# A change to a kernel

A Trainium2 kernel in Tile. Each change is traced through the code before it is run; then its result is given, and at the end why.

## The inputs

From the reference program:

~~~python
kernel_name = 'mk_conv_seq_d2_conv_nchw512_101b3e'
~~~

The reference program's inputs, by name, type and shape:

~~~text
x: float32 [8, 512, 32, 32]
L0_conv_gn_w: float32 [512]
L0_conv_gn_b: float32 [512]
L0_conv_qkv_w: float32 [1536, 512]
L0_conv_qkv_b: float32 [1536]
L0_conv_proj_w: float32 [512, 512]
L0_conv_proj_b: float32 [512]
L1_conv_wq: float32 [512, 512]
L1_conv_wk: float32 [512, 512]
L1_conv_wv: float32 [512, 512]
L1_conv_wo: float32 [512, 512]
L1_conv_ln_w: float32 [512]
L1_conv_ln_b: float32 [512]
~~~

## The kernel

This version passes the check below.

~~~python
from contextlib import ExitStack
import concourse.bass as bass
import concourse.tile as tile
from concourse import mybir
from concourse.bass import ts
from concourse.masks import make_identity, make_lower_triangular
from concourse._compat import with_exitstack
F32 = mybir.dt.float32
BF16 = mybir.dt.bfloat16
AF = mybir.ActivationFunctionType
ALU = mybir.AluOpType
AX = mybir.AxisListType
PSUM = bass.MemoryType.PSUM
DRAM = bass.MemoryType.DRAM
P = 128
B = 8
C = 512
N = 1024
CT = C // P
NB = N // P
NH = 2
HALF = N // NH
HEADS = 8
HD = 64
NPAIR = HEADS // 2
GROUP = 16
TOP = 256
RT = TOP // P
GN_EPS = 1e-5
LN_EPS = 1e-5
QK_SCALE = HD ** -0.5
SEL_SCALE = C ** -0.5
CLIP = 80.0
XT = 4
ET = mybir.EngineType
ORDERED = {ET.PE, ET.DVE, ET.Activation, ET.Pool}
F32_MAX = 3.4028234663852886e38
SLOT = """
take- sc0+ sc1+ spread inv- empty0 keep1+ fill1 keep0+ sub1 sub0 val6- exp1 sc2+ max1+
exp0 sc3+ sub3 div- empty1 sub7 sub4 fill2 keep2+ max3+ exp3 val0 max2+ val1 exp7 exp4
add1 add3 keep3+ add4 sub5 val3 sc4+ sc5+ empty2 fill3 exp5 val7 add7 empty3 sub2 keep5+
val5 max4+ val4 max5+ sub6 fill4 keep4+ empty4 add5 exp2 sc6+ max6+ exp6 sc7+ add2 keep6+
max7+ add6 keep7+ fill0+ turn+ den neg+ val2
"""
BATCH = """
vkeep6- square1 inv-- put4 put2 holder- add3--- keep1 square2 back4--- att0-- att1-- who-
row6 put1 row0 add4--- row7 keep0 back7--- square0 row3 keep6 attk0-- put0 square3 vo0 row5
vput7- square6 getx- vput4- attk1-- keep3 square7 square5 add7--- vput5- back6--- keep7
finite vo1 attput-- add6--- vput0- vkeep0 keep5 spread1 spread0 selt1- fetch1-- imp1 imp0
count2 fetch0-- put6 selt0- count5 vo3 count7 vkeep1 selk1- selk0- qk1- count6 count3 qk0-
fetch5-- qk2- vput6- vput3- stats0- stats1- vput2- qk3- root0- stats2- root2- fetch2-- norm0-
vkeep3 put5 norm2- vput1- root1- vo4 vkeep4 stats3- fetch3-- norm1- vo2 root3- back0--
fetch6-- fetch4-- norm3- fetch7-- normt1- normt0- count4 vkeep2 add0-- put3 put7 back5--
normt2- normt3- scale2- scale3- row4+ add5-- back1-- scale1- count0 back2-- vo5 scale0-
count1 square4+ keep4+ place score0- score1- clip- back3-- vo6 vkeep5 pick0 add1-- exp- vo7
getv- add2-- pick1 row2+ probt- vkeep7 row1+ probk- keep2+
"""
END = """
vput7-- put2- keep1- add3---- square1- att0--- put1- holder-- inv--- who-- row0- vkeep6--
back4---- square2- row6- attk0--- row3- back7---- add7---- att1--- square0- back6----
add4---- row7- keep0- put4- square6- row5- keep6- keep7- attk1--- vo1- vo0- vput0-- put0-
getx-- square3- square5- add6---- keep3- attput--- square7- fetch1--- keep5- finite- selt1--
spread0- spread1- vkeep1- imp1- vput5-- imp0- put6- selt0-- fetch6--- count5- fetch5---
selk0-- fetch3--- selk1-- vo3- qk0-- count7- vkeep0- count6- count3- qk1-- fetch0--- put5-
qk2-- stats1-- stats0-- root1-- fetch2--- vkeep3- back0--- root0-- vo4- qk3-- stats2--
count2- fetch4--- root2-- norm0-- vput0- norm1-- vkeep4- put3- add0--- stats3-- root3--
normt0-- vo2- vput2-- norm2-- vput4-- vput6-- normt1-- row4 scale1-- norm3-- normt2--
normt3-- vput1-- vkeep2- scale2-- scale0-- square4 keep4 fetch7--- scale3-- count1- vo5-
count0- score1-- back5--- score0-- put7- add5--- clip-- vput3-- vo6- count4- place- vo7-
vkeep5- exp-- pick0- vkeep7- back3--- row1 probt-- vkeep6- back1--- inv-- add1--- probk--
row2 keep1 square2 square1 back2--- getv-- put1 back4--- att0-- add3--- add2--- vput1- keep2
row7 pick1- row0 row3 row6 put4 holder- keep0 square7 square3 back7--- put2 keep7 attk0--
add4--- who- add7--- att1-- row5 getx- square5 vo0 keep3 square0 attk1-- attput-- fetch5--
fetch4-- square6 put0 vput5- vo1 back6--- fetch1-- finite keep6 selt1- selt0- keep5 spread0
vkeep0 spread1 imp0 imp1 selk0- add6--- selk1- vo3 vput7- vput3- count2 vkeep1 fetch2--
count5 fetch0-- fetch3-- fetch7-- put5 count3 qk0- stats0- qk1- root0- count7 qk2- stats1-
norm0- count6 root1- qk3- put3 vkeep3 stats2- stats3- vo2 vo4 put6 root2- root3- back0--
norm3- norm2- norm1- fetch6-- vkeep2 count0 add0-- normt2- back5-- vput4- vput6- vkeep4
normt1- normt3- scale2- vput4 normt0- add5-- scale3- scale1- vo5 scale0- score1- put7 vput2-
count1 count4 place back1-- pick1 score0- back2-- vo6 vkeep5 clip- add2-- pick0 vo7 holder
exp- probt- add1-- vput0 vkeep6 getv- vkeep7 probk- back3-- back4-- who back6-- att1- att0-
inv- back7-- attk0- attk1- vput2 getx add3-- selt0 add4-- attput- selk0 add7-- fetch0-
fetch7- selt1 selk1 vput6 fetch3- qk0 stats0 add6-- qk2 fetch1- qk1 root0 fetch2- stats2
root2 norm2 stats1 root1 qk3 fetch6- norm0 back0- stats3 vput7 norm1 normt1 root3 vput3 norm3
fetch4- vput1 normt2 fetch5- scale2 vput5 back1- normt3 scale3 normt0 scale1 scale0 add0-
add1- getv score0 score1 clip back4- back5- back3- exp back6- probt probk att0 inv att1 attk0
attk1 add4- attput add6- back7- fetch2 fetch3 fetch0 add5- fetch1 fetch4 back2 fetch6 add3-
add2 back2- back6 fetch7 back4 fetch5 add2- add6 add7- back0 back3 add0 add4 add3 back5 add5
back1 back7 add7 add1
"""
def in_order(text):
    steps = []
    for word in text.split():
        name = word.rstrip("+-")
        ahead = word.count("+") - word.count("-")
        kind = name.rstrip("0123456789")
        steps.append((kind, ahead, int(name[len(kind):] or 0)))
    return steps
@with_exitstack
def attention_then_topk_attention(
    ctx: ExitStack,
    tc: tile.TileContext,
    x: bass.AP,
    gn_w: bass.AP,
    gn_b: bass.AP,
    qkv_wT: bass.AP,
    qkv_b: bass.AP,
    v_b: bass.AP,
    proj_wT: bass.AP,
    proj_b: bass.AP,
    wqT: bass.AP,
    wkT: bass.AP,
    wvT: bass.AP,
    woT: bass.AP,
    ln_w: bass.AP,
    ln_b: bass.AP,
    out: bass.AP,
):
    nc = tc.nc
    const = ctx.enter_context(tc.tile_pool(name="const", bufs=1))
    dram = ctx.enter_context(tc.tile_pool(name="dram", bufs=1, space=DRAM))
    x1_dram = [dram.tile([P, CT, N], F32, tag=f"x1d{b}", name=f"x1d{b}") for b in range(B)]
    ident = const.tile([P, P], F32, tag="ident", name="ident")
    make_identity(nc, ident)
    def vector_of(src, cols, name):
        t = const.tile([P, cols], F32, tag=name, name=name)
        nc.scalar.dma_start(t, src)
        return t
    def rsqrt(pool, v, cols, eps, name):
        ve = pool.tile([P, cols], F32, tag="rs_ve", name=f"rs_ve_{name}")
        nc.vector.tensor_scalar_add(ve, v, eps)
        y = pool.tile([P, cols], F32, tag="rs_y", name=f"rs_y_{name}")
        nc.scalar.activation(y, ve, AF.Sqrt)
        nc.vector.reciprocal(y, y)
        t = pool.tile([P, cols], F32, tag="rs_t", name=f"rs_t_{name}")
        nc.vector.tensor_mul(t, y, y)
        nc.vector.tensor_mul(t, t, ve)
        nc.vector.tensor_scalar(t, t, -0.5, 1.5, ALU.mult, ALU.add)
        r = pool.tile([P, cols], F32, tag="rs_r", name=f"rs_r_{name}")
        nc.vector.tensor_mul(r, y, t)
        return r
    xp = ctx.enter_context(tc.tile_pool(name="xp", bufs=1))
    wide = ctx.enter_context(tc.tile_pool(name="wide", bufs=1))
    keep_pool = ctx.enter_context(tc.tile_pool(name="r1", bufs=2))
    x_dram = [dram.tile([N, C], F32, tag=f"sx{b}", name=f"sx{b}") for b in range(B)]
    v_dram = [dram.tile([N, C], F32, tag=f"sv{b}", name=f"sv{b}") for b in range(B)]
    a_dram = [dram.tile([TOP, C], F32, tag=f"sa{b}", name=f"sa{b}") for b in range(B)]
    lw = vector_of(ln_w, CT, "lw")
    lb = vector_of(ln_b, CT, "lb")
    before = const.tile([P, P], F32, tag="before", name="before")
    iota_f = const.tile([P, TOP], F32, tag="iota_f", name="iota_f")
    token = const.tile([P, NB, 2], BF16, tag="token", name="token")
    def constants():
        make_lower_triangular(nc, before, val=1.0, diag=False)
        nc.gpsimd.iota(
            iota_f, pattern=[[1, TOP]], base=0, channel_multiplier=0,
            allow_small_or_imprecise_dtypes=True,
        )
        part = const.tile([P, 2, NB], F32, tag="part", name="part")
        nc.gpsimd.iota(
            part[:, 0, :], pattern=[[0, NB]], base=0, channel_multiplier=1,
            allow_small_or_imprecise_dtypes=True,
        )
        nc.gpsimd.iota(
            part[:, 1, :], pattern=[[P, NB]], base=0, channel_multiplier=0,
            allow_small_or_imprecise_dtypes=True,
        )
        nc.vector.tensor_copy(token, part.rearrange("p k a -> p a k"))
    def load_x1(b):
        if b % 2:
            t = pools["x2"].tile([P, CT, N], F32, tag="x2", name=f"x1_{b}")
        else:
            t = xp.tile([P, CT, N], F32, tag="x1", name=f"x1_{b}")
        for c in range(CT):
            nc.sync.dma_start(t[:, c, :], x1_dram[b][:, c, :])
        x1[b] = t
    def load_layer1():
        t = wide.tile([P, CT, 3 * C], F32, tag="w3", name="w1")
        for i, (name, src) in enumerate((("q", wqT), ("k", wkT), ("vo", None))):
            w[name] = t[:, :, ts(i, C)]
        load_x1(0)
        for name, src in (("q", wqT), ("k", wkT)):
            nc.sync.dma_start(w[name], src.rearrange("(k p) o -> p k o", p=P))
    tiles, pools, x1, w = {}, {"r1": keep_pool}, {}, {}
    def bank(key):
        if key not in tiles:
            tiles[key] = pools["g"].tile(
                [P, C], F32, tag="g", name="b_" + "_".join(map(str, key))
            )
        return tiles[key]
    def get(pool, key, shape, tag, bufs, dtype=F32):
        if key not in tiles:
            name = "_".join(map(str, key))
            tiles[key] = pools[pool].tile(shape, dtype, tag=tag, name=name, bufs=bufs)
        return tiles[key]
    def row(b, j):
        pt = bank(("pt", b, j))
        for c in range(CT):
            nc.tensor.transpose(pt[:, ts(c, P)], x1[b][:, c, ts(j, P)], ident)
    def square(b, j):
        norm = get("r1", ("norm", b), [P, NB], "norm", 2)
        sq = keep_pool.tile([P, C], F32, tag="sq", name=f"sq_{b}_{j}", bufs=1)
        nc.scalar.activation(sq, tiles["pt", b, j], AF.Square, accum_out=norm[:, j : j + 1])
    def keep_row(b, j):
        nc.scalar.copy(get("r1", ("xT", b, j), [P, C], "xT", XT), tiles["pt", b, j])
    def put(b, j):
        nc.scalar.dma_start(x_dram[b][ts(j, P), :], tiles["xT", b, j])
    def finite(b, _):
        norm = tiles["norm", b]
        fin = keep_pool.tile([P, NB], F32, tag="fin", name=f"fin_{b}")
        nc.vector.tensor_scalar(fin, norm, 0.0, F32_MAX, ALU.max, ALU.min)
        col = get("r1", ("col", b), [P, NB], "col", 2)
        nc.vector.scalar_tensor_tensor(col, norm, F32_MAX, fin, ALU.is_le, ALU.mult)
    def spread_row(b, j):
        pi = bank(("pi", b, j))
        for i in range(NB // 2):
            nb = j * (NB // 2) + i
            nc.tensor.transpose(
                pi[:, ts(i, P)], tiles["col", b][:, nb : nb + 1].broadcast_to([P, P]), ident
            )
    def imp(b, j):
        t = get("rp", ("imp", b), [P, N], "imp", 1)
        nc.scalar.copy(t[:, ts(j, HALF)], tiles["pi", b, j])
    def count(b, j):
        cnt = get("r1", ("count", b), [P, 3, NB], "count", 2)
        imps = tiles["imp", b]
        mine = tiles["col", b][:, j : j + 1]
        lo, hi = j * P, (j + 1) * P
        junk = tiles.get("junk")
        if junk is None:
            junk = pools["rp"].tile([P, N], F32, tag="junk", name=f"junk_{b}_{j}", bufs=1)
        if lo:
            nc.vector.tensor_scalar(
                junk[:, :lo], imps[:, :lo], mine, None, ALU.is_ge, ALU.add,
                accum_out=cnt[:, 0, j : j + 1],
            )
        else:
            nc.vector.memset(cnt[:, 0, 0:1], 0.0)
        nc.vector.tensor_scalar(
            junk[:, lo:], imps[:, lo:], mine, None, ALU.is_gt, ALU.add,
            accum_out=cnt[:, 1, j : j + 1],
        )
        nc.vector.scalar_tensor_tensor(
            junk[:, lo:hi], imps[:, lo:hi], mine, before, ALU.is_equal, ALU.mult,
            accum_out=cnt[:, 2, j : j + 1],
        )
    def vo(b, j):
        pv = bank(("pv", b, j))
        for k in range(CT):
            nc.tensor.matmul(
                pv, x1[b][:, k, ts(j, P)], w["vo"][:, k, :],
                start=(k == 0), stop=(k == CT - 1),
            )
    def vkeep(b, j):
        if ("V", b) not in tiles:
            if b % 3:
                tiles["V", b] = pools["up"].tile([P, NB, C], F32, tag=f"V{b % 3}", name=f"V_{b}")
            else:
                tiles["V", b] = xp.tile([P, CT, N], F32, tag="x0", name=f"V_{b}").rearrange(
                    "p c (a n) -> p (c a) n", n=C
                )
        V = tiles["V", b]
        nc.scalar.copy(V[:, j, :], tiles["pv", b, j])
    def vput(b, j):
        nc.scalar.dma_start(v_dram[b][ts(j, P), :], tiles["V", b][:, j, :])
    def place(b, _):
        cnt = tiles["count", b]
        t = get("rp", ("place", b), [P, NB], "place", 2)
        nc.vector.tensor_add(t, cnt[:, 0, :], cnt[:, 1, :])
        nc.vector.tensor_add(t, t, cnt[:, 2, :])
        nc.vector.tensor_copy(get("rp", ("at", b), [P, NB], "at", 4, mybir.dt.uint32), t)
    def pick(b, j):
        for i in range(NB // 2):
            nb = j * (NB // 2) + i
            t = get("rp", ("pick", b, nb), [P, TOP], "pick", NB, BF16)
            nc.vector.tensor_scalar(
                t, iota_f, tiles["place", b][:, nb : nb + 1], None, ALU.is_equal
            )
    def holder(b, _):
        pn = bank(("pn", b))
        for rb in range(RT):
            for nb in range(NB):
                nc.tensor.matmul(
                    pn[:, ts(rb, 2)], tiles["pick", b, nb][:, ts(rb, P)], token[:, nb, :],
                    start=(nb == 0), stop=(nb == NB - 1),
                )
    def who(b, _):
        f = pools["rp"].tile([P, RT], F32, tag="who", name=f"who_{b}")
        pn = tiles["pn", b][:, : 2 * RT].rearrange("p (r k) -> p r k", k=2)
        nc.vector.tensor_reduce(f, pn, AX.X, ALU.add)
        nc.vector.tensor_copy(get("rp", ("who", b), [P, RT], "holder", 2, mybir.dt.uint32), f)
    def gather(name, pool, src):
        def step(b, _):
            t = get(pool, (name, b), [P, RT, C], name, 2)
            for rb in range(RT):
                nc.gpsimd.indirect_dma_start(
                    t[:, rb, :], None, src[b][:, :],
                    bass.IndirectOffsetOnAxis(
                        ap=tiles["who", b][:, rb : rb + 1], axis=0
                    ),
                    bounds_check=N - 1, oob_is_err=False,
                )
        return step
    def selt(b, j):
        pt = bank(("st", b, j)).rearrange("p (a n) -> p a n", n=TOP)
        for a in range(2):
            for rb in range(RT):
                nc.tensor.transpose(
                    pt[:, a, ts(rb, P)], tiles["sel", b][:, rb, ts(2 * j + a, P)], ident
                )
    def selk(b, j):
        t = get("mp", ("selT", b), [P, CT, TOP], "selT", 1)
        nc.scalar.copy(
            t[:, 2 * j : 2 * j + 2, :],
            tiles["st", b, j].rearrange("p (a n) -> p a n", n=TOP),
        )
    def qk(b, i):
        which, rb = divmod(i, RT)
        pp = bank(("pp", b, i))
        for k in range(CT):
            nc.tensor.matmul(
                pp, tiles["selT", b][:, k, ts(rb, P)], w["qk"[which]][:, k, :],
                start=(k == 0), stop=(k == CT - 1),
            )
    def stats(b, i):
        bs = pools["mp"].tile([P, 6], F32, tag="bs", name=f"lbs_{b}_{i}", bufs=4)
        nc.vector.bn_stats(bs, tiles["pp", b, i])
        mv = get("mp", ("mv", b, i), [P, 2], "mv", 6)
        nc.vector.bn_aggr(mv, bs)
        nc.vector.tensor_scalar_add(
            get("mp", ("ve", b, i), [P, 1], "ve", 6), mv[:, 1:2], LN_EPS
        )
    def root(b, i):
        nc.scalar.activation(
            get("mp", ("sd", b, i), [P, 1], "sd", 6), tiles["ve", b, i], AF.Sqrt
        )
    def normal(b, i):
        which, rb = divmod(i, RT)
        ve, y = tiles["ve", b, i], tiles["sd", b, i]
        nc.vector.reciprocal(y, y)
        t = pools["mp"].tile([P, 1], F32, tag="nt", name=f"nt_{b}_{i}", bufs=4)
        nc.vector.tensor_mul(t, y, y)
        nc.vector.tensor_mul(t, t, ve)
        nc.vector.tensor_scalar(t, t, -0.5, 1.5, ALU.mult, ALU.add)
        nc.vector.tensor_mul(t, t, y)
        rows_ = get("mp", ("rows", b, which), [P, RT, C], "rows", 2)
        nc.vector.tensor_scalar(
            rows_[:, rb, :], tiles["pp", b, i], tiles["mv", b, i][:, 0:1], t,
            ALU.subtract, ALU.mult,
        )
    def normt(b, i):
        which, c2 = divmod(i, CT // 2)
        pt = bank(("nt", b, i)).rearrange("p (a n) -> p a n", n=TOP)
        for a in range(2):
            for rb in range(RT):
                nc.tensor.transpose(
                    pt[:, a, ts(rb, P)],
                    tiles["rows", b, which][:, rb, ts(2 * c2 + a, P)], ident,
                )
    def scale(b, i):
        which, c2 = divmod(i, CT // 2)
        pt = tiles["nt", b, i].rearrange("p (a n) -> p a n", n=TOP)
        t = get("mp", ("t", b, which), [P, CT, TOP], "t" + "qk"[which], 1)
        for a in range(2):
            c = 2 * c2 + a
            if which == 0:
                nc.scalar.activation(
                    t[:, c, :], pt[:, a, :], AF.Identity,
                    bias=lb[:, c : c + 1], scale=lw[:, c : c + 1],
                )
            else:
                nc.vector.tensor_scalar(
                    t[:, c, :], pt[:, a, :], lw[:, c : c + 1], lb[:, c : c + 1],
                    ALU.mult, ALU.add,
                )
    def score(b, rb):
        if ("sc", b) not in tiles:
            bank(("sc", b))
        psc = tiles["sc", b].rearrange("p (a n) -> p a n", n=TOP)
        for k in range(CT):
            nc.tensor.matmul(
                psc[:, rb, :], tiles["t", b, 0][:, k, ts(rb, P)], tiles["t", b, 1][:, k, :],
                start=(k == 0), stop=(k == CT - 1),
            )
    def clip(b, _):
        psc = tiles["sc", b].rearrange("p (a n) -> p a n", n=TOP)
        fin = pools["mp"].tile([P, RT, TOP], F32, tag="sfin", name=f"sfin_{b}", bufs=1)
        nc.vector.tensor_scalar(fin, psc, 0.0, 0.0, ALU.mult, ALU.is_equal)
        s = get("mp", ("s", b), [P, RT, TOP], "s", 1)
        nc.vector.tensor_scalar(s, psc, SEL_SCALE, CLIP, ALU.mult, ALU.min)
        nc.vector.scalar_tensor_tensor(s, s, -CLIP, fin, ALU.max, ALU.mult)
        nc.vector.tensor_reduce(
            get("mp", ("nm", b), [P, RT], "nm", 2), s, AX.X, ALU.max, negate=True
        )
    def exp(b, _):
        s, den = tiles["s", b], get("mp", ("den", b), [P, RT], "den", 2)
        for rb in range(RT):
            nc.scalar.activation(
                s[:, rb, :], s[:, rb, :], AF.Exp, bias=tiles["nm", b][:, rb : rb + 1],
                accum_out=den[:, rb : rb + 1],
            )
    def inv(b, _):
        nc.vector.reciprocal(tiles["den", b], tiles["den", b])
    def probt(b, _):
        pt = bank(("ppt", b)).rearrange("p (a n) -> p a n", n=TOP)
        for jb in range(RT):
            for rb in range(RT):
                nc.tensor.transpose(
                    pt[:, jb, ts(rb, P)], tiles["s", b][:, rb, ts(jb, P)], ident
                )
    def probk(b, _):
        nc.scalar.copy(
            get("mp", ("sT", b), [P, RT, TOP], "sT", 1),
            tiles["ppt", b].rearrange("p (a n) -> p a n", n=TOP),
        )
    def att(b, rb):
        pa = bank(("pa", b, rb))
        for jb in range(RT):
            nc.tensor.matmul(
                pa, tiles["sT", b][:, jb, ts(rb, P)], tiles["vs", b][:, jb, :],
                start=(jb == 0), stop=(jb == RT - 1),
            )
    def attk(b, rb):
        t = get("mp", ("att", b), [P, RT, C], "att", 1)
        nc.vector.tensor_scalar_mul(
            t[:, rb, :], tiles["pa", b, rb], tiles["den", b][:, rb : rb + 1]
        )
    def attput(b, _):
        nc.sync.dma_start(
            a_dram[b].rearrange("(r p) c -> p r c", p=P), tiles["att", b]
        )
    def fetch(b, j):
        nc.gpsimd.indirect_dma_start(
            tiles["V", b][:, j, :], None, a_dram[b][:, :],
            bass.IndirectOffsetOnAxis(ap=tiles["at", b][:, j : j + 1], axis=0),
            bounds_check=TOP - 1, oob_is_err=False,
        )
    def residual(b, i):
        ct, hf = divmod(i, NH)
        t = get("op", ("y", b, i), [P, HALF], "y", 6)
        nc.sync.dma_start(t, x1_dram[b][:, ct, ts(hf, HALF)])
    def back(b, i):
        ct, hf = divmod(i, NH)
        po = bank(("po", b, i))
        for j in range(HALF // P):
            nc.tensor.transpose(
                po[:, ts(j, P)],
                tiles["V", b][:, hf * (HALF // P) + j, ts(ct, P)], ident,
            )
    def add(b, i):
        ct, hf = divmod(i, NH)
        y = tiles["y", b, i]
        nc.vector.tensor_add(y, tiles["po", b, i], y)
        nc.sync.dma_start(out[b, ts(ct, P), ts(hf, HALF)], y)
    STEPS1 = {
        "row": row, "square": square, "keep": keep_row, "put": put, "finite": finite,
        "spread": spread_row, "imp": imp, "count": count, "vo": vo, "vkeep": vkeep,
        "vput": vput, "place": place, "pick": pick, "holder": holder, "who": who,
        "getx": gather("sel", "mp", x_dram), "getv": gather("vs", "mp", v_dram),
        "selt": selt, "selk": selk, "qk": qk, "stats": stats, "root": root,
        "norm": normal, "normt": normt, "scale": scale, "score": score, "clip": clip,
        "exp": exp, "inv": inv, "probt": probt, "probk": probk, "att": att,
        "attk": attk, "attput": attput, "fetch": fetch, "back": back, "add": add,
    }
    EARLY = {"row", "square", "keep", "put", "finite", "spread", "imp", "count", "vo", "vkeep", "vput"}
    def layer1():
        with ExitStack() as st:
            for name, bufs in (("x2", 1), ("rp", 2), ("up", 1), ("mp", 2), ("op", 3)):
                pools[name] = st.enter_context(tc.tile_pool(name=f"{name}_1", bufs=bufs))
            pools["g"] = st.enter_context(tc.tile_pool(name="ps_g1", bufs=8, space=PSUM))
            order = in_order(BATCH)
            steps = []
            for t in range(-1, B - 2):
                if 0 <= t:
                    steps.append(("load", t + 1, 0))
                steps += [
                    (name, t + ahead, i) for name, ahead, i in order
                    if 0 <= t + ahead and (t + ahead or name not in EARLY)
                ]
            steps.append(("load", B - 1, 0))
            steps += [(name, B - 1 + ahead, i) for name, ahead, i in in_order(END)]
            loads = iter([(b, i) for name, b, i in steps if name == "add"])
            with tc.manual_schedule(engines=ORDERED):
                for _ in range(4):
                    residual(*next(loads))
                for name, b, i in steps:
                    if name == "load":
                        load_x1(b)
                        continue
                    STEPS1[name](b, i)
                    if name == "add":
                        for one in [next(loads, None)]:
                            if one:
                                residual(*one)
    def layer0():
        with ExitStack() as st:
            qp = st.enter_context(tc.tile_pool(name="qp", bufs=2))
            wpool = st.enter_context(tc.tile_pool(name="w0", bufs=1))
            vp = st.enter_context(tc.tile_pool(name="vp", bufs=2))
            op = st.enter_context(tc.tile_pool(name="op0", bufs=NPAIR + 2))
            ep = st.enter_context(tc.tile_pool(name="ep", bufs=14))
            mp = st.enter_context(tc.tile_pool(name="mp0", bufs=1))
            ap = st.enter_context(tc.tile_pool(name="ap", bufs=2))
            rp = st.enter_context(tc.tile_pool(name="rp0", bufs=2))
            sp = st.enter_context(tc.tile_pool(name="sp", bufs=2))
            ps_m = st.enter_context(tc.tile_pool(name="ps_m", bufs=1, space=PSUM))
            ps_s = st.enter_context(tc.tile_pool(name="ps_s", bufs=2, space=PSUM))
            ps_a = st.enter_context(tc.tile_pool(name="ps_a", bufs=1, space=PSUM))
            ps_g = st.enter_context(tc.tile_pool(name="ps_g", bufs=1, space=PSUM))
            def load_x(b):
                t = xp.tile([P, CT, N], F32, tag=f"x{b % 2}", name=f"x_{b}")
                for c in range(CT):
                    nc.sync.dma_start(t[:, c, :], x[b, ts(c, P), :])
                return t
            hs = {0: load_x(0)}
            gw = vector_of(gn_w, CT, "gw")
            gb = vector_of(gn_b, CT, "gb")
            wqkv = wide.tile([P, CT, 3 * C], F32, tag="w3", name="wqkv")
            wsrc = qkv_wT.rearrange("(k p) o -> p k o", p=P)
            for part in range(3):
                nc.sync.dma_start(wqkv[:, :, ts(part, C)], wsrc[:, :, ts(part, C)])
            bqkv = vector_of(qkv_b, 3 * CT, "bqkv")
            wp = wpool.tile([P, CT, C], F32, tag="wp", name="wp")
            nc.sync.dma_start(wp, proj_wT.rearrange("(k p) o -> p k o", p=P))
            bp = vector_of(proj_b, CT, "bp")
            gmat = wpool.tile([P, P], F32, tag="gmat", name="gmat")
            g3 = gmat.rearrange("p (g j) -> p g j", j=GROUP)
            nc.gpsimd.memset(gmat, 1.0 / GROUP)
            nc.gpsimd.affine_select(
                out=g3, in_=g3, compare_op=ALU.is_ge, fill=0.0, base=0,
                pattern=[[-GROUP, P // GROUP], [0, GROUP]], channel_multiplier=1,
            )
            nc.gpsimd.affine_select(
                out=g3, in_=g3, compare_op=ALU.is_ge, fill=0.0, base=GROUP - 1,
                pattern=[[GROUP, P // GROUP], [0, GROUP]], channel_multiplier=-1,
            )
            ones0 = wpool.tile([P, P], F32, tag="ones0", name="ones0")
            nc.gpsimd.memset(ones0, 1.0)
            vs, qs, ks, os = {}, {}, {}, {}
            raw, high, sums, avs, dens, gns, groups, resid = {}, {}, {}, {}, {}, {}, {}, {}
            def norm_stats(b, c):
                if c == 0:
                    gns[b] = sp.tile([P, CT, 2], F32, tag="mv", name=f"mv_{b}")
                bs = sp.tile([P, NH, 6], F32, tag="bs", name=f"bs_{b}_{c}")
                for hf in range(NH):
                    nc.vector.bn_stats(bs[:, hf, :], hs[b][:, c, ts(hf, HALF)])
                nc.vector.bn_aggr(gns[b][:, c, :], bs)
            def norm_mean(b):
                mv = gns[b]
                pm = ps_g.tile([P, HALF], F32, tag="g", name=f"pm_{b}")
                nc.tensor.matmul(pm[:, :CT], gmat, mv[:, :, 0], start=True, stop=True)
                gm = sp.tile([P, CT], F32, tag="gm", name=f"gm_{b}")
                nc.vector.tensor_copy(gm, pm[:, :CT])
                d = sp.tile([P, CT], F32, tag="gd", name=f"gd_{b}")
                nc.vector.tensor_sub(d, mv[:, :, 0], gm)
                nc.vector.tensor_mul(d, d, d)
                nc.vector.tensor_add(d, d, mv[:, :, 1])
                gns[b] = gm, d
            def norm_apply(b):
                xt = hs[b]
                gm, d = gns.pop(b)
                pv = ps_g.tile([P, HALF], F32, tag="g", name=f"pv_{b}")
                nc.tensor.matmul(pv[:, :CT], gmat, d, start=True, stop=True)
                rstd = rsqrt(sp, pv[:, :CT], CT, GN_EPS, f"gn{b}")
                sc = sp.tile([P, CT], F32, tag="gsc", name=f"gsc_{b}")
                nc.vector.tensor_mul(sc, rstd, gw)
                sh = sp.tile([P, CT], F32, tag="gsh", name=f"gsh_{b}")
                nc.vector.tensor_mul(sh, gm, sc)
                nc.vector.tensor_sub(sh, gb, sh)
                for c in range(CT):
                    nc.vector.tensor_scalar(
                        xt[:, c, :], xt[:, c, :], sc[:, c : c + 1], sh[:, c : c + 1],
                        ALU.mult, ALU.add,
                    )
            def project(p, which, hf):
                b, hp = divmod(p, NPAIR)
                all_ = (qs, ks)[which]
                ot = which * CT + hp
                def fill(pq):
                    for k in range(CT):
                        nc.tensor.matmul(
                            pq, wqkv[:, k, ts(ot, P)], hs[b][:, k, ts(hf, HALF)],
                            start=(k == 0), stop=(k == CT - 1),
                        )
                def empty(pq):
                    if hf == 0:
                        all_[p] = qp.tile([P, N], F32, tag="qk"[which], name=f"{'qk'[which]}_{p}")
                    nc.scalar.activation(
                        all_[p][:, ts(hf, HALF)], pq, AF.Identity, bias=bqkv[:, ot : ot + 1],
                    )
                return fill, empty
            def v_tokens(m, part):
                b, hm = divmod(m, NPAIR // 2)
                def fill(pv):
                    for j in range(2):
                        for k in range(CT):
                            nc.tensor.matmul(
                                pv[:, ts(j, 2 * P)], hs[b][:, k, ts(2 * part + j, P)],
                                wqkv[:, k, 2 * C + hm * 2 * P : 2 * C + (hm + 1) * 2 * P],
                                start=(k == 0), stop=(k == CT - 1),
                            )
                def empty(pv):
                    if part == 0:
                        vs[m] = vp.tile([P, NB, 2 * P], F32, tag="v", name=f"v_{m}")
                    nc.scalar.copy(
                        vs[m][:, ts(part, 2), :], pv.rearrange("p (a c) -> p a c", c=2 * P)
                    )
                return fill, empty
            def project_out(b, mt, hf):
                def fill(po):
                    for k in range(CT):
                        nc.tensor.matmul(
                            po, wp[:, k, ts(mt, P)], os[b * NPAIR + k][:, ts(hf, HALF)],
                            start=(k == 0), stop=(k == CT - 1),
                        )
                def empty(po):
                    xr = resid.pop((b, mt, hf))
                    nc.vector.scalar_tensor_tensor(
                        xr, po, pb[:, mt : mt + 1], xr, ALU.add, ALU.add,
                    )
                    nc.sync.dma_start(x1_dram[b][:, mt, ts(hf, HALF)], xr)
                return fill, empty
            def load_residual(b, mt, hf):
                xr = rp.tile([P, HALF], F32, tag="xr", name=f"xr_{b}_{mt}_{hf}")
                nc.sync.dma_start(xr, x[b, ts(mt, P), ts(hf, HALF)])
                resid[b, mt, hf] = xr
            pb = wpool.tile([P, CT], F32, tag="pb", name="pb")
            def bias_out(mt):
                def fill(pt):
                    for k in range(CT):
                        nc.tensor.matmul(
                            pt[:, :1], wp[:, k, ts(mt, P)],
                            bqkv[:, 2 * CT + k : 2 * CT + k + 1],
                            start=(k == 0), stop=(k == CT - 1),
                        )
                def empty(pt):
                    nc.vector.tensor_add(pb[:, mt : mt + 1], pt[:, :1], bp[:, mt : mt + 1])
                return fill, empty
            PAIRS = B * NPAIR
            UNITS = PAIRS * NH
            def side(t):
                todo = []
                p, hf = divmod(t, NH)
                b, at = divmod(t, NPAIR * NH)
                m, part = divmod(t, 2 * NH)
                if hf == 0 and p + 1 < PAIRS:
                    todo += [project(p + 1, 1, h) for h in range(NH)]
                if hf == 1 and p + 2 < PAIRS:
                    todo += [project(p + 2, 0, h) for h in range(NH)]
                if m + 1 < PAIRS // 2:
                    todo.append(v_tokens(m + 1, part))
                if 1 <= at <= CT:
                    if b:
                        todo += [project_out(b - 1, at - 1, h) for h in range(NH)]
                    else:
                        todo.append(bias_out(at - 1))
                if t == UNITS - 3:
                    todo += [turned_values(mt) for mt in range(CT)] + [joint(0)]
                if t == UNITS - 2:
                    todo += [joint(c) for c in range(1, CT)] + [token_rows(j) for j in range(2)]
                if t == UNITS - 1:
                    todo += [token_rows(j) for j in range(2, 7)]
                return todo
            def turned_values(mt):
                def fill(pt):
                    for c in range(CT):
                        nc.tensor.transpose(pt[:, ts(c, P)], pair[:, c, ts(mt, P)], ident)
                def empty(pt):
                    if mt == 0:
                        tiles["wvn"] = vp.tile([P, NB, 2 * P], F32, tag="v", name="wvn").rearrange(
                            "p (m a) c -> p m (a c)", m=CT
                        )
                    nc.scalar.copy(tiles["wvn"][:, mt, :], pt)
                pair = tiles["pair"]
                return fill, empty
            def joint(c):
                def fill(pt):
                    for mt in range(CT):
                        nc.tensor.matmul(
                            pt, tiles["wvn"][:, mt, ts(c, P)], tiles["pair"][:, mt, C:],
                            start=(mt == 0), stop=(mt == CT - 1),
                        )
                def empty(pt):
                    nc.scalar.copy(w["vo"][:, c, :], pt)
                return fill, empty
            def token_rows(j):
                def fill(pt):
                    tiles["pt", 0, j] = pt
                    row(0, j)
                def empty(pt):
                    square(0, j)
                    keep_row(0, j)
                    put(0, j)
                return fill, empty
            def token_values(j):
                def fill(pv):
                    tiles["pv", 0, j] = pv
                    vo(0, j)
                def empty(pv):
                    vkeep(0, j)
                    vput(0, j)
                return fill, empty
            sides, banks = {}, {}
            def fill(t, i):
                if t not in sides:
                    sides[t] = side(t)
                if i < len(sides[t]):
                    banks[t, i] = ps_g.tile([P, HALF], F32, tag="g", name=f"g_{t}_{i}")
                    sides[t][i][0](banks[t, i])
            def empty(t, i):
                if (t, i) in banks:
                    sides[t][i][1](banks.pop((t, i)))
            def scores(t, j):
                p, hf = divmod(t, NH)
                sc = ps_s.tile([P, 2, HALF], F32, tag="s", name=f"sc_{t}_{j}")
                for hh in range(2):
                    r = slice(HD * hh, HD * hh + HD)
                    nc.tensor.matmul(
                        sc[:, hh, :], ks[p][r, ts(j, P)], qs[p][r, ts(hf, HALF)],
                        start=True, stop=True,
                    )
                banks["s", t, j] = sc
                raw[t, j] = ep.tile([P, 2, HALF], F32, tag="e", name=f"e_{t}_{j}")
            def keep(t, j):
                nc.scalar.copy(raw[t, j], banks["s", t, j])
            def highest(t, j):
                if j == 1:
                    high[t] = mp.tile([P, 2, HALF], F32, tag="high", name=f"high_{t}")
                nc.vector.tensor_tensor(
                    high[t], banks["s", t, j], raw[t, 0] if j == 1 else high[t], ALU.max
                )
            def turn(t, _):
                m = high.pop(t).rearrange("p a n -> p (a n)")
                pt = ps_s.tile([P, 2 * HALF // P, P], F32, tag="s", name=f"pt_{t}")
                for i in range(2 * HALF // P):
                    nc.tensor.transpose(pt[:, i, :], m[:, ts(i, P)], ident)
                banks["t", t] = pt
            def negate(t, _):
                nm = sp.tile([P, 2 * HALF // P], F32, tag="nm", name=f"nm_{t}")
                nc.vector.tensor_reduce(nm, banks.pop(("t", t)), AX.X, ALU.max, negate=True)
                high[t] = nm
            def spread(t, _):
                nm = high.pop(t)
                ns = ps_m.tile([P, 2, HALF], F32, tag="m", name=f"ns_{t}")
                flat = ns.rearrange("p a n -> p (a n)")
                for i in range(2 * HALF // P):
                    nc.tensor.transpose(
                        flat[:, ts(i, P)], nm[:, i : i + 1].broadcast_to([P, P]), ident
                    )
                high[t] = ns
            def shift(t, j):
                nc.vector.tensor_tensor(raw[t, j], raw[t, j], high[t], ALU.add)
            def exponential(t, j):
                nc.scalar.activation(raw[t, j], raw[t, j], AF.Exp, scale=QK_SCALE)
            def add(t, j):
                if j == 1:
                    sums[t] = ap.tile([P, 2, HALF], F32, tag="es", name=f"es_{t}", bufs=1)
                nc.gpsimd.tensor_add(sums[t], raw[t, 0] if j == 1 else sums[t], raw[t, j])
            def values(t, j):
                p, hf = divmod(t, NH)
                if j == FIRST:
                    avs[t] = ps_a.tile([P, HALF], F32, tag="av", name=f"av_{t}")
                e = raw[t, j]
                for hh in range(2):
                    nc.tensor.matmul(
                        avs[t][HD * hh : HD * hh + HD, :],
                        vs[p // 2][:, j, (p % 2) * P + HD * hh : (p % 2) * P + HD * hh + HD],
                        e[:, hh, :], start=(j == FIRST), stop=(j == LAST),
                    )
            def total(t, _):
                den = ps_s.tile([P, 2, HALF], F32, tag="s", name=f"den_{t}")
                es = sums.pop(t)
                for hh in range(2):
                    nc.tensor.matmul(
                        den[HD * hh : HD * hh + HD, 0, :], ones0[:, :HD], es[:, hh, :],
                        start=True, stop=True,
                    )
                dens[t] = den
            def take(t, _):
                ri = ap.tile([P, HALF], F32, tag="ri", name=f"ri_{t}")
                nc.scalar.copy(ri, dens[t][:, 0, :])
                dens[t] = ri
            def invert(t, _):
                nc.vector.reciprocal(dens[t], dens[t])
            def divide(t, _):
                p, hf = divmod(t, NH)
                if hf == 0:
                    os[p] = op.tile([P, N], F32, tag="o", name=f"o_{p}")
                nc.vector.tensor_mul(os[p][:, ts(hf, HALF)], avs.pop(t), dens.pop(t))
            STEPS = {
                "sc": scores, "keep": keep, "max": highest, "turn": turn, "neg": negate,
                "spread": spread, "sub": shift, "exp": exponential, "add": add, "val": values,
                "den": total, "take": take, "inv": invert, "div": divide,
                "fill": fill, "empty": empty,
            }
            order = in_order(SLOT)
            by_age = sorted(
                (-ahead, i, j) for i, (name, ahead, j) in enumerate(order) if name == "val"
            )
            FIRST, LAST = by_age[0][2], by_age[-1][2]
            last = []
            def also(step):
                if len(last) % 3 == 2:
                    pt = ps_g.tile([P, HALF], F32, tag="g", name=f"last_{len(last)}")
                else:
                    pt = ps_s.tile([P, 2, HALF], F32, tag="s", name=f"last_{len(last)}")[:, 0, :]
                step[0](pt)
                last.append((step[1], pt))
                if len(last) > 1:
                    last[-2][0](last[-2][1])
            def importance(j):
                def fill(pi):
                    tiles["pi", 0, j] = pi
                    spread_row(0, j)
                return fill, lambda pi: imp(0, j)
            def spare(name):
                return ep.tile([P, 2, HALF], F32, tag="e", name=name).rearrange("p a n -> p (a n)")
            def count_first(j):
                tiles["junk"] = spare(f"junk_{j}")
                count(0, j)
                del tiles["junk"]
            def begin_layer1():
                also(token_rows(7))
                also(token_values(0))
                finite(0, 0)
                also(token_values(1))
                tiles["imp", 0] = spare("imp_0")
                also(importance(0))
                also(importance(1))
                also(token_values(2))
                count_first(0)
                count_first(1)
                total(UNITS - 1, 0)
            def finish():
                outs = [(mt, hf) for hf in range(NH) for mt in range(CT)]
                for i, one in enumerate(outs):
                    load_residual(B - 1, *one)
                    also(project_out(B - 1, *one))
                    if i < 5:
                        also(token_values(3 + i))
                    if i < 6:
                        count_first(2 + i)
                last[-1][0](last[-1][1])
            with tc.manual_schedule(engines=ORDERED):
                for c in range(CT):
                    norm_stats(0, c)
                norm_mean(0)
                norm_apply(0)
                first = [project(0, which, hf) for which in (1, 0) for hf in range(NH)]
                first += [v_tokens(0, part) for part in range(2 * NH)]
                first += [project(1, 0, hf) for hf in range(NH)]
                for i, (begin, end) in enumerate(first):
                    pt = ps_g.tile([P, HALF], F32, tag="g", name=f"first_{i}")
                    begin(pt)
                    end(pt)
                for t in range(-1, UNITS + 1):
                    b, at = divmod(t, NPAIR * NH)
                    norm = 0 <= t and b + 1 < B
                    if norm and at == 0:
                        hs[b + 1] = load_x(b + 1)
                    if b == B - 1 and at == 0:
                        pair = tiles["pair"] = xp.tile([P, CT, N], F32, tag="x0", name="pair")
                        for i, src in enumerate((wvT, woT)):
                            nc.sync.dma_start(
                                pair[:, :, ts(i, C)], src.rearrange("(k p) o -> p k o", p=P)
                            )
                    if t == 2:
                        constants()
                    if t == UNITS - 3:
                        load_layer1()
                    if 0 < b < B and 1 <= at <= CT:
                        for hf in range(NH):
                            load_residual(b - 1, at - 1, hf)
                    for name, ahead, j in order:
                        if 0 <= t + ahead < UNITS and (name, t) != ("den", UNITS - 1):
                            STEPS[name](t + ahead, j)
                        if norm and name == "div" and at < CT:
                            norm_stats(b + 1, at)
                        if norm and at == CT - 1 and (name, j) == ("empty", 1):
                            norm_mean(b + 1)
                        if norm and at == CT - 1 and (name, j) == ("empty", 3):
                            norm_apply(b + 1)
                    if t == UNITS - 1:
                        begin_layer1()
                finish()
    layer0()
    layer1()
def kernel(**inputs):
    import numpy as _np
    import concourse.bacc as _bacc
    import concourse.tile as _tile
    from concourse import mybir as _mybir
    from concourse.bass_utils import run_bass_kernel_spmd as _run
    def whole(a):
        return _np.ascontiguousarray(a)
    def columns(a):
        return whole(_np.reshape(a, (-1, P)).T)
    i = {name: _np.asarray(a) for name, a in inputs.items()}
    laid = {
        "x": whole(i["x"]).reshape(B, C, N),
        "gn_w": columns(i["L0_conv_gn_w"]),
        "gn_b": columns(i["L0_conv_gn_b"]),
        "qkv_wT": whole(i["L0_conv_qkv_w"].T),
        "qkv_b": columns(i["L0_conv_qkv_b"]),
        "v_b": whole(i["L0_conv_qkv_b"][2 * C :]).reshape(1, C),
        "proj_wT": whole(i["L0_conv_proj_w"].T),
        "proj_b": columns(i["L0_conv_proj_b"]),
        "wqT": whole(i["L1_conv_wq"].T),
        "wkT": whole(i["L1_conv_wk"].T),
        "wvT": whole(i["L1_conv_wv"].T),
        "woT": whole(i["L1_conv_wo"].T),
        "ln_w": columns(i["L1_conv_ln_w"]),
        "ln_b": columns(i["L1_conv_ln_b"]),
    }
    nc = _bacc.Bacc("TRN2", target_bir_lowering=False, num_devices=1)
    arrays, args = {}, []
    for name, a in laid.items():
        arrays[f"in_{name}_dram"] = a
        args.append(
            nc.dram_tensor(f"in_{name}_dram", a.shape, _mybir.dt.from_np(a.dtype), kind="ExternalInput").ap()
        )
    args.append(nc.dram_tensor("out_0_dram", (B, C, N), F32, kind="ExternalOutput").ap())
    with _tile.TileContext(nc) as tc:
        attention_then_topk_attention(tc, *args)
    r = _run(nc, [arrays], core_ids=[0])
    return r.results[0]["out_0_dram"].reshape(B, C, 32, 32)
~~~

## The check

Each version is built for the chip and then run in the instruction-level simulator with its race detector on. The run must end, and the outputs must be finite and agree with the reference within bounds. A version can fail by a data race, a semaphore race, a deadlock, NaN or inf, wrong values, a read of memory that it has not written, or a refusal by the build. The simulator fills memory that was never written with NaN and refuses most reads of bytes that still belong to an earlier tile. Tile gives a tile its slot at its first write; tiles of one tag take their slots in the order in which the code first writes them, while other ready work may be reordered; a deadlock over slots is found when the kernel is built. The race detector takes semaphore waits and drains, with what follows from them, as order. Queue order serves between TensorE's matmuls and transposes, except in the row-tile case below; on another engine it does not order a compute instruction's write after an earlier compute instruction's read, whatever the distance. It also counts as data races, when nothing orders them, two engines on one PSUM bank and 32-partition quadrant, reads included; two matmuls from different row tiles of one tiling mode into one bank and quadrant; and two Pool instructions in which different Q7 cores both read or both write the same 16 partitions, the cores being counted from each operand's start partition. A wait on an engine's compute instruction covers its earlier compute instructions. Most reads of SBUF or PSUM bytes last written under another tensor's name are refused, padding included.

## Change 1, to the kernel above

~~~diff
--- before.py
+++ after.py
@@ -620,8 +620,9 @@
                     )
                     nc.sync.dma_start(x1_dram[b][:, mt, ts(hf, HALF)], xr)
                 return fill, empty
-            def load_residual(b, mt, hf):
-                xr = rp.tile([P, HALF], F32, tag="xr", name=f"xr_{b}_{mt}_{hf}")
+            def load_residual(b, mt, hf, xr=None):
+                if xr is None:
+                    xr = rp.tile([P, HALF], F32, tag="xr", name=f"xr_{b}_{mt}_{hf}")
                 nc.sync.dma_start(xr, x[b, ts(mt, P), ts(hf, HALF)])
                 resid[b, mt, hf] = xr
             pb = wpool.tile([P, CT], F32, tag="pb", name="pb")
@@ -654,13 +655,22 @@
                         todo += [project_out(b - 1, at - 1, h) for h in range(NH)]
                     else:
                         todo.append(bias_out(at - 1))
+                if t == UNITS - 4:
+                    held.append(todo.pop())
+                    todo += [turned_values(0), turned_values(1)]
                 if t == UNITS - 3:
-                    todo += [turned_values(mt) for mt in range(CT)] + [joint(0)]
+                    todo += [
+                        held.pop(), turned_values(2), turned_values(3), joint(0), joint(1),
+                    ]
                 if t == UNITS - 2:
-                    todo += [joint(c) for c in range(1, CT)] + [token_rows(j) for j in range(2)]
+                    todo += [
+                        joint(2), joint(3), token_values(0), token_rows(0), token_values(1),
+                    ]
                 if t == UNITS - 1:
-                    todo += [token_rows(j) for j in range(2, 7)]
+                    todo += [token_values(2), token_rows(1)]
+                    todo += [project_out(B - 1, mt, 0) for mt in range(3)]
                 return todo
+            held = []
             def turned_values(mt):
                 def fill(pt):
                     for c in range(CT):
@@ -819,27 +829,32 @@
                 tiles["junk"] = spare(f"junk_{j}")
                 count(0, j)
                 del tiles["junk"]
+            outs = [(CT - 1, 0)] + [(mt, 1) for mt in range(CT)]
             def begin_layer1():
-                also(token_rows(7))
-                also(token_values(0))
+                for one in outs[:2]:
+                    load_residual(B - 1, *one)
+                for one in (
+                    token_rows(2), token_rows(3), token_values(3), token_rows(4), token_rows(5),
+                    token_values(4), token_rows(6), token_rows(7), token_values(5),
+                ):
+                    also(one)
                 finite(0, 0)
-                also(token_values(1))
                 tiles["imp", 0] = spare("imp_0")
                 also(importance(0))
                 also(importance(1))
-                also(token_values(2))
-                count_first(0)
-                count_first(1)
+                also(token_values(6))
+                for j in range(4):
+                    count_first(j)
                 total(UNITS - 1, 0)
             def finish():
-                outs = [(mt, hf) for hf in range(NH) for mt in range(CT)]
                 for i, one in enumerate(outs):
-                    load_residual(B - 1, *one)
+                    if i > 1:
+                        load_residual(B - 1, *one, spare(f"xr_last_{3 + i}")[:, :HALF])
                     also(project_out(B - 1, *one))
-                    if i < 5:
-                        also(token_values(3 + i))
-                    if i < 6:
-                        count_first(2 + i)
+                    if i == 0:
+                        also(token_values(7))
+                    if i < 4:
+                        count_first(4 + i)
                 last[-1][0](last[-1][1])
             with tc.manual_schedule(engines=ORDERED):
                 for c in range(CT):
@@ -871,6 +886,9 @@
                     if 0 < b < B and 1 <= at <= CT:
                         for hf in range(NH):
                             load_residual(b - 1, at - 1, hf)
+                    if t == UNITS - 1:
+                        for mt in range(3):
+                            load_residual(B - 1, mt, 0, spare(f"xr_last_{mt}")[:, :HALF])
                     for name, ahead, j in order:
                         if 0 <= t + ahead < UNITS and (name, t) != ("den", UNITS - 1):
                             STEPS[name](t + ahead, j)
~~~

### Trace

1. The hunks in order.
   - `load_residual` takes an optional destination `xr`; without one it still uses `rp` tag `xr` (2 slots).
   - `side`: at t=60 one item goes into `held` and two `turned_values` are added. At t=61, 62 and 63 the lists change. These touch `ps_g`, `wvn` (`vp` tag `v`), `w["vo"]`, `V_0` (`xp` tag `x0`) and `os`.
   - `begin_layer1` and `finish`: new order of token rows, values, counts and outputs, using `ps_s`/`ps_g` through `also` and `ep` through `spare`.
   - Main loop: at t=63, three residual loads into `ep` spares.

2. List lengths. SLOT has fill and empty for indices 0 to 4 only, so a sixth item would vanish. UNITS=64.
   - t=60: p=30, hf=0 gives `project(31,1,0)` and `project(31,1,1)`; m+1=16 is not below 16; b=7, at=4 gives `project_out(6,3,0)` and `(6,3,1)`. One popped and two added makes 5.
   - t=61: p+2=32 and at=5 add nothing, so 5.
   - t=62: 5. t=63: 2+3=5.
   
   No item is dropped.

3. Is `held` filled before it is popped? `side(60)` is first evaluated by `fill0+` in trip 59, and `side(61)` by `fill0+` in trip 60. `held = []` is a local of `layer0` that runs before the loop. The popped item is `todo.pop()`, the last one, `project_out(6,3,1)`.

4. The delayed `project_out(6,3,1)` reads `os[24..27]`, with `op` at NPAIR+2 = 6 slots. `os[28]` and `os[29]` fill the pool; `os[30]` is first written by `div(60)` in trip 61. Does that divide wait on a matmul queued behind it? The held item is index 0 of t=61, so its fill runs at the end of trip 60, ahead of `div-` in trip 61. Its residual was loaded at t=60 into `rp`, and the next `rp` request comes only in `begin_layer1`. There is no cycle.

5. `wvn` now takes its slot in trip 60. Tag `v` has 2 slots, held by `vs[14]` (t=56..59) and `vs[15]`. Is `vs[14]` still needed? The last value step is `val6-`, `values(59,6)` in trip 60, placed just after `fill1`. `turned_values(0)` is index 3, and `empty3` comes well after. The ScalarE copy therefore waits on an earlier TensorE instruction. `pair` was loaded at t=56.

6. `joint(0)` is index 3 of t=61. It reads `wvn` rows 0..3: rows 0 and 1 written in trip 60, rows 2 and 3 by indices 1 and 2. SLOT has `empty2 fill3`, so all four are emptied first. Its output goes to `w["vo"]`, set by `load_layer1()` at the top of trip 61. The `wqkv` slot it replaces was last read by the t=60 projections, which precede it.

7. `token_values(0)` is index 2 of t=62 and reads all four rows of `w["vo"]`. Rows 2 and 3 come from indices 0 and 1; SLOT has `empty1 sub7 sub4 fill2`, so row 3 is written first. `vkeep(0,0)` first writes `V_0` into tag `x0`, which `pair` owns. The last reader of `pair` is the fill of `joint(3)`, index 1, ahead of `empty2`. `x1[0]` was loaded in trip 61 after the last reader of `x_7` (t=60).

8. The t=63 project_outs read `os[28..31]` in half 0. Who writes `os[31]` half 0? `div(62)`, in trip 63, p=31 and hf=0. SLOT gives `div- empty1 sub7 sub4 fill2`; the first project_out is index 2, so the write precedes it. That divide depends on `values(62,6)` (earlier in the trip) and `total(62)` (trip 62), so TensorE stalling at `fill2` waits on nothing later than itself.

9. `ep` slots, 14 of tag `e`. `keep` is ahead by one, so at the top of trip 63 `raw[63,0..7]` hold 8 and 6 slots come from `raw[62]`.
   - The three spares need slots of `raw[62]`. Only `raw[62,6]` still has a reader, `val6-` early in trip 63, before `empty2` wants a residual. Nothing else in trip 63 allocates `e`.
   - `begin_layer1` takes `imp_0` and four junks, giving 8 spares so far; by then `raw[63]` is finished except index 6.
   - `finish` takes four junks and three residuals; `values(63,6)` has run in trip 64.
   
   Every release is earlier in program order.

10. The spare operand: `rearrange("p a n -> p (a n)")` then `[:, :HALF]` gives [128,512] FP32, the shape of `x[b, ts(mt,P), ts(hf,HALF)]` and of `po`. The DMA writes exactly the bytes read by `scalar_tensor_tensor`, under that tile's name. One input is PSUM and one SBUF, within the Trainium skill's PSUM page rule of at most one PSUM tensor input on VectorE.

11. Banks in `also`. `begin_layer1` makes 9+2+1 = 12 calls, indices 0..11; index 11 uses `ps_g` (11 % 3 == 2) and stays unemptied. Index 10 is emptied by that call, so both `ps_s` slots are free when `total` takes one. Trip 64 uses no `ps_g`; `take-` releases the den bank. `finish` starts at index 12 on `ps_s`. For three consecutive calls the slots are s, s, g, and each is emptied after the next fill, so a slot is emptied before it is wanted again.

12. Coverage and data order.
    - Rows: 0 (t=62), 1 (t=63), 2..7 (begin).
    - Values: 0, 1, 2, then 3, 4, 5, 6, then 7 in `finish`.
    - Counts: 0..3 and 4..7.
    - Outputs of batch 7: three in the loop and five in `outs`, eight in all.
    
    `finite(0, 0)` follows `also(token_values(5))`, which empties `token_rows(7)`, so all eight `norm` columns exist. The counts follow `also(token_values(6))`, which empties `importance(1)`, so the whole of `imp_0` is written.

13. `finish` reads `os[31]` half 1, written by `div(63)` in trip 64, before `finish`. `outs[:2]` uses the two `rp` slots, both free since trip 61; `(7,3,0)` and `(7,0,1)` are popped at i=0 and 1, the other three come from spares loaded just ahead. No residual key is missed.

14. No place yields a fault. The riskiest new access is the half-0 project_out at t=63 reading `os[31]`, closed by `div- empty1 sub7 sub4 fill2`; next is `V_0` over `pair`, closed by `joint(3)` at index 1. The forecast is that the version passes.

Verdict before the run: it passes the check (chance of passing: 90 in 100).

### Result

The version passed the check.

## Why change 1 passed

A near version deadlocked:

~~~text
DeadlockException: Deadlock detected!
Tile xr_7_0_0_10071 (needed by I-10072, InstDMACopy from kernel.py::625) is waiting for a slot of tag 'xr' of pool 'rp0' (bufs=2); all of that tag's slots are held by xr_6_3_0_9634, xr_6_3_1_9636.
Tile x1_2_10480 (needed by I-10481, InstDMACopy from kernel.py::175) is waiting for a slot of tag 'x1' of pool 'xp' (bufs=1); all of that tag's slots are held by x1_0_9768.
Tile o_30_9821 (needed by I-9822, InstTensorTensor from kernel.py::798) is waiting for a slot of tag 'o' of pool 'op0' (bufs=6); all of that tag's slots are held by o_24_7976, o_25_8299, o_26_8645, o_27_8924, o_28_9211, o_29_9526.
[cut]
~~~

From that version to this one (the hunks that bear on the fault; 4 others are left out):

~~~diff
--- before.py
+++ after.py
@@ -656,17 +657,17 @@
                         todo.append(bias_out(at - 1))
                 if t == UNITS - 4:
-                    held.extend([todo.pop(), todo.pop()])
+                    held.append(todo.pop())
+                    todo += [turned_values(0), turned_values(1)]
                 if t == UNITS - 3:
                     todo += [
-                        turned_values(0), held.pop(), turned_values(1), held.pop(),
-                        turned_values(2),
+                        held.pop(), turned_values(2), turned_values(3), joint(0), joint(1),
                     ]
                 if t == UNITS - 2:
-                    todo += [turned_values(3)] + [joint(c) for c in range(CT)]
+                    todo += [
+                        joint(2), joint(3), token_values(0), token_rows(0), token_values(1),
+                    ]
                 if t == UNITS - 1:
-                    todo += [
-                        token_rows(0), token_values(0), project_out(B - 1, 0, 0),
-                        project_out(B - 1, 1, 0), token_rows(1),
-                    ]
+                    todo += [token_values(2), token_rows(1)]
+                    todo += [project_out(B - 1, mt, 0) for mt in range(3)]
                 return todo
             held = []
~~~

The fragile place is `project_out(6,3,1)`, which the change moves from the list of t=60 to that of t=61. It reads `os[24]` to `os[27]`. Pool `op0` has NPAIR + 2 = 6 slots for tag `o`, and o_24 to o_29 hold them all. `div-` in trip 61 makes the first write to o_30, so it needs o_24's last reader to run without waiting on VectorE work behind that divide.

The passing version puts `held.pop()` at index 0 of t=61. Its fill is `fill0+` at the end of trip 60, and `project_out(6,3,0)` stays at index 2 of t=60. Both matmul groups precede the divide.

The near version moved both items to indices 1 and 3 of t=61. SLOT has `div- empty1 sub7 sub4 fill2`, then `empty2 fill3`. The divide waits for the matmuls of `fill3`. The single `ps_g` slot cannot pass to `fill2` until `empty1`, a VectorE instruction placed after the divide. That closes the cycle, and the message names o_30 waiting on o_24 to o_29.

The xr line and the x1_2 line are most likely consequences: xr_6_3_0 and xr_6_3_1 are released only after `empty1` and `empty3` of t=61, which are both stuck. The rule, in-order engines under `manual_schedule` with a slot freed only after its tile's last access, comes from the code and the message.

On a chip. No chip run of this version is shown, and a pass in the simulator leaves that open.

The trace in hindsight. The forecast was right. Step 4 decided it: it asked whether the divide waits on a matmul queued behind it, counted o_24 to o_29 in six slots, and closed the question with index 0 of t=61 running at the end of trip 60. Steps 5, 7, 9 and 11 closed the other slot and bank risks and step 8 the early read of `os[31]`; the counts of steps 9 and 11 (14 slots of `e`, 12 calls of `also` before `finish`) recount correctly. Step 13 has one slip: `also` empties an item only at the next call, so (7,0,1) is popped at i=2, by that trip's `also(project_out(...))`, and not at i=1; its residual was loaded in `begin_layer1`, so the conclusion stands. In step 9, "Nothing else in trip 63" holds for the SLOT steps alone, since `begin_layer1` is called at the end of that trip; its tiles are counted in the next bullet. None rested on a left-out line. The pass settles, in the build and the simulator, that `wvn`, `V_0` and the spare residuals get their slots.

To carry over. When a tile's last reader is moved later in a hand-ordered schedule, find the first write that needs its slot, and check that the reader comes before it without waiting for anything queued behind that write, a shared single-slot PSUM bank included.
